# AttentionB: weight-group prefetch and hi/lo split rescheduled, with the subtraction moved from GpSimd to VectorE

A Trainium2 kernel in raw Bass, reviewed for correctness before it was run.

## The reference

~~~python
import numpy as np
import jax
import jax.numpy as jnp
def _softmax(x, axis=-1):
    return jax.nn.softmax(x, axis=axis)
def _gelu(x):
    return jax.nn.gelu(x, approximate=True)
def _silu(x):
    return jax.nn.silu(x)
def _sigmoid(x):
    return jax.nn.sigmoid(x)
def _layernorm(x, axis=-1, eps=1e-05):
    m = jnp.mean(x, axis=axis, keepdims=True)
    v = jnp.var(x, axis=axis, keepdims=True)
    return (x - m) / jnp.sqrt(v + eps)
def _scatter_add(tgt, idx, src, axis=0):
    return tgt.at[idx].add(src)
def _segment_sum(src, seg, n):
    return jax.ops.segment_sum(src, seg, n)
kernel_name = 'mk_sandwich_d1_jaxref_r8_a1e629'
def setup_inputs(seed: int=0):
    np.random.seed(seed)
    _w = jnp.asarray
    def _L0_attn_setup():
        import jax, jax.numpy as jnp
        import numpy as np
        D_MODEL = 256
        N_HEADS = 16
        D_HEAD = D_MODEL // N_HEADS
        key = jax.random.key(seed)
        ks = jax.random.split(key, 5)
        s = 0.02
        return {'x': jax.random.normal(ks[0], (4, 256, D_MODEL), dtype=jnp.float32), 'Wq': jax.random.normal(ks[1], (D_MODEL, D_MODEL), dtype=jnp.float32) * s, 'Wk': jax.random.normal(ks[2], (D_MODEL, D_MODEL), dtype=jnp.float32) * s, 'Wv': jax.random.normal(ks[3], (D_MODEL, D_MODEL), dtype=jnp.float32) * s, 'Wo': jax.random.normal(ks[4], (D_MODEL, D_MODEL), dtype=jnp.float32) * s}
    _L0_attn_in = _L0_attn_setup()
    def _L0_ffn_setup():
        import jax, jax.numpy as jnp
        import numpy as np
        H = 256
        NH = 32
        KVH = 4
        HD = 128
        E = 32
        TOPK = 8
        I = 128
        EPS = 1e-05
        THETA = 10000.0
        def _rmsnorm(x, w, eps=EPS):
            xf = x.astype(jnp.float32)
            var = jnp.mean(xf * xf, axis=-1, keepdims=True)
            return (w * (xf * jax.lax.rsqrt(var + eps))).astype(x.dtype)
        def _rope(x, pos):
            d = x.shape[-1]
            inv_freq = 1.0 / THETA ** (jnp.arange(0, d, 2, dtype=jnp.float32) / d)
            ang = pos.astype(jnp.float32)[:, None] * inv_freq[None, :]
            cos = jnp.cos(ang)[None, :, None, :]
            sin = jnp.sin(ang)[None, :, None, :]
            x1, x2 = jnp.split(x, 2, axis=-1)
            return jnp.concatenate([x1 * cos - x2 * sin, x1 * sin + x2 * cos], axis=-1)
        key = jax.random.key(seed)
        ks = jax.random.split(key, 16)
        s = 0.02
        n = lambda k, shape: jax.random.normal(k, shape, dtype=jnp.float32) * s
        return {'hidden_states': jax.random.normal(ks[0], (1, 64, H), dtype=jnp.float32), 'ln1_w': jnp.ones((H,), jnp.float32), 'ln2_w': jnp.ones((H,), jnp.float32), 'Wq': n(ks[1], (H, NH * HD)), 'Wk': n(ks[2], (H, KVH * HD)), 'Wv': n(ks[3], (H, KVH * HD)), 'Wo': n(ks[4], (NH * HD, H)), 'Wr': n(ks[5], (H, E)), 'expert_bias': jax.random.normal(ks[6], (E,), dtype=jnp.float32) * 0.1, 'Wg': n(ks[7], (E, H, I)), 'Wu': n(ks[8], (E, H, I)), 'Wd': n(ks[9], (E, I, H)), 'Wsg': n(ks[10], (H, I)), 'Wsu': n(ks[11], (H, I)), 'Wsd': n(ks[12], (I, H))}
    _L0_ffn_in = _L0_ffn_setup()
    _d = {'L0_attn_x': _L0_attn_in['x'], 'L0_attn_Wq': _L0_attn_in['Wq'], 'L0_attn_Wk': _L0_attn_in['Wk'], 'L0_attn_Wv': _L0_attn_in['Wv'], 'L0_attn_Wo': _L0_attn_in['Wo'], 'L0_ffn_ln1_w': _L0_ffn_in['ln1_w'], 'L0_ffn_ln2_w': _L0_ffn_in['ln2_w'], 'L0_ffn_Wq': _L0_ffn_in['Wq'], 'L0_ffn_Wk': _L0_ffn_in['Wk'], 'L0_ffn_Wv': _L0_ffn_in['Wv'], 'L0_ffn_Wo': _L0_ffn_in['Wo'], 'L0_ffn_Wr': _L0_ffn_in['Wr'], 'L0_ffn_expert_bias': _L0_ffn_in['expert_bias'], 'L0_ffn_Wg': _L0_ffn_in['Wg'], 'L0_ffn_Wu': _L0_ffn_in['Wu'], 'L0_ffn_Wd': _L0_ffn_in['Wd'], 'L0_ffn_Wsg': _L0_ffn_in['Wsg'], 'L0_ffn_Wsu': _L0_ffn_in['Wsu'], 'L0_ffn_Wsd': _L0_ffn_in['Wsd']}
    _x0 = _d['L0_attn_x']
    _d['L0_attn_x'] = jax.random.normal(jax.random.fold_in(jax.random.key(seed), 1), (4, 256, 256), dtype=_x0.dtype)
    del _x0
    return _d
def reference(L0_attn_x, L0_attn_Wq, L0_attn_Wk, L0_attn_Wv, L0_attn_Wo, L0_ffn_ln1_w, L0_ffn_ln2_w, L0_ffn_Wq, L0_ffn_Wk, L0_ffn_Wv, L0_ffn_Wo, L0_ffn_Wr, L0_ffn_expert_bias, L0_ffn_Wg, L0_ffn_Wu, L0_ffn_Wd, L0_ffn_Wsg, L0_ffn_Wsu, L0_ffn_Wsd):
    def _L0_attn_ref(x, Wq, Wk, Wv, Wo):
        import jax, jax.numpy as jnp
        import numpy as np
        D_MODEL = 256
        N_HEADS = 16
        D_HEAD = D_MODEL // N_HEADS
        B, T, D = x.shape
        H, Dh = (N_HEADS, D_HEAD)
        q = (x @ Wq.T).reshape(B, T, H, Dh).transpose(0, 2, 1, 3)
        k = (x @ Wk.T).reshape(B, T, H, Dh).transpose(0, 2, 1, 3)
        v = (x @ Wv.T).reshape(B, T, H, Dh).transpose(0, 2, 1, 3)
        scale = Dh ** (-0.5)
        scores = jnp.einsum('bhqd,bhkd->bhqk', q, k) * scale
        causal = jnp.tril(jnp.ones((T, T), dtype=bool))
        scores = jnp.where(causal, scores, -jnp.inf)
        attn = jax.nn.softmax(scores, axis=-1)
        out = jnp.einsum('bhqk,bhkd->bhqd', attn, v)
        out = out.transpose(0, 2, 1, 3).reshape(B, T, D)
        return out @ Wo.T
    def _L0_ffn_ref(hidden_states, ln1_w, ln2_w, Wq, Wk, Wv, Wo, Wr, expert_bias, Wg, Wu, Wd, Wsg, Wsu, Wsd):
        import jax, jax.numpy as jnp
        import numpy as np
        H = 256
        NH = 32
        KVH = 4
        HD = 128
        E = 32
        TOPK = 8
        I = 128
        EPS = 1e-05
        THETA = 10000.0
        def _rmsnorm(x, w, eps=EPS):
            xf = x.astype(jnp.float32)
            var = jnp.mean(xf * xf, axis=-1, keepdims=True)
            return (w * (xf * jax.lax.rsqrt(var + eps))).astype(x.dtype)
        def _rope(x, pos):
            d = x.shape[-1]
            inv_freq = 1.0 / THETA ** (jnp.arange(0, d, 2, dtype=jnp.float32) / d)
            ang = pos.astype(jnp.float32)[:, None] * inv_freq[None, :]
            cos = jnp.cos(ang)[None, :, None, :]
            sin = jnp.sin(ang)[None, :, None, :]
            x1, x2 = jnp.split(x, 2, axis=-1)
            return jnp.concatenate([x1 * cos - x2 * sin, x1 * sin + x2 * cos], axis=-1)
        B, S, _ = hidden_states.shape
        resid = hidden_states
        h = _rmsnorm(hidden_states, ln1_w)
        pos = jnp.arange(S)
        q = (h @ Wq).reshape(B, S, NH, HD)
        k = (h @ Wk).reshape(B, S, KVH, HD)
        v = (h @ Wv).reshape(B, S, KVH, HD)
        q = _rope(q, pos)
        k = _rope(k, pos)
        rep = NH // KVH
        k = jnp.repeat(k, rep, axis=2)
        v = jnp.repeat(v, rep, axis=2)
        scores = jnp.einsum('bqhd,bkhd->bhqk', q, k) / jnp.sqrt(jnp.float32(HD))
        causal = jnp.tril(jnp.ones((S, S), dtype=bool))
        scores = jnp.where(causal[None, None], scores, jnp.float32(-1000000000.0))
        attn = jax.nn.softmax(scores, axis=-1)
        o = jnp.einsum('bhqk,bkhd->bqhd', attn, v).reshape(B, S, NH * HD) @ Wo
        x = resid + o
        resid = x
        h = _rmsnorm(x, ln2_w)
        t = h.reshape(-1, H)
        T = t.shape[0]
        router_scores = jax.nn.sigmoid(t @ Wr)
        _, idx = jax.lax.top_k(router_scores + expert_bias[None, :], TOPK)
        w = jnp.take_along_axis(router_scores, idx, axis=1)
        w = w / jnp.sum(w, axis=-1, keepdims=True)
        wfull = jnp.zeros((T, E), jnp.float32).at[jnp.arange(T)[:, None], idx].set(w)
        g = jnp.einsum('th,ehi->tei', t, Wg)
        u = jnp.einsum('th,ehi->tei', t, Wu)
        act = jax.nn.silu(g) * u
        moe = jnp.einsum('tei,te,eih->th', act, wfull, Wd)
        shared = jax.nn.silu(t @ Wsg) * (t @ Wsu) @ Wsd
        return resid + (moe + shared).reshape(B, S, H)
    x = L0_attn_x
    x = x + _layernorm(_L0_attn_ref(_layernorm(x, axis=-1), L0_attn_Wq, L0_attn_Wk, L0_attn_Wv, L0_attn_Wo), axis=-1)
    x = x + _layernorm(_L0_ffn_ref(_layernorm(x, axis=-1), L0_ffn_ln1_w, L0_ffn_ln2_w, L0_ffn_Wq, L0_ffn_Wk, L0_ffn_Wv, L0_ffn_Wo, L0_ffn_Wr, L0_ffn_expert_bias, L0_ffn_Wg, L0_ffn_Wu, L0_ffn_Wd, L0_ffn_Wsg, L0_ffn_Wsu, L0_ffn_Wsd), axis=-1)
    return x
_drawn_inputs = setup_inputs
def setup_inputs(seed=0):
    import zlib
    import numpy as np
    out = dict(_drawn_inputs(seed))
    spreads = {'L0_ffn_ln1_w': (1.0, 0.6), 'L0_ffn_ln2_w': (1.0, 0.6)}
    factors = {'L0_ffn_Wq': 8.0,
     'L0_ffn_Wk': 8.0,
     'L0_ffn_Wr': 8.0,
     'L0_ffn_expert_bias': 8.0,
     'L0_ffn_Wg': 8.0,
     'L0_ffn_Wu': 8.0,
     'L0_ffn_Wd': 8.0,
     'L0_ffn_Wsg': 8.0,
     'L0_ffn_Wsu': 8.0,
     'L0_ffn_Wsd': 8.0}
    for name, (base, spread) in spreads.items():
        noise = np.random.default_rng([zlib.crc32(name.encode()), seed]).standard_normal(out[name].shape)
        drawn = base * np.exp(spread * noise) if base else spread * noise
        out[name] = jnp.asarray(drawn.astype(out[name].dtype))
    for name, factor in factors.items():
        out[name] = (out[name] * factor).astype(out[name].dtype)
    return out
~~~

## The kernel before

This version passed the check below.

Parts that the change does not touch are left out, as marked.

~~~python
from contextlib import ExitStack
import numpy as np
import concourse.bass as bass
from concourse import mybir
F32 = mybir.dt.float32
F32R = mybir.dt.float32r
BF16 = mybir.dt.bfloat16
ALU = mybir.AluOpType
ACT = mybir.ActivationFunctionType
AX = mybir.AxisListType.X
PART = 128
NB, SEQ, D = 4, 256, 256
NC = D // PART
NTT = SEQ // PART
NT = NB * NTT
SLOT = 2 * NC * SEQ
EPS = 1e-5
NEG = -1e30
HPI, PAIRS = 8, 4
PCOLS = PART + SEQ
A_HEADS, A_DH = 16, 16
A_ITS = NB * A_HEADS // HPI
A_QKV = 3 * HPI * A_DH
STACK = 64
KV, DH = 4, 128
B_ITS = NB * KV
B_QKV = HPI * DH + 2 * DH
B_WQ = NC * B_QKV
B_WO = HPI * D
B_W = B_WQ + B_WO
WQUART = B_W // 4
NE, TOPK, FF = 32, 8, 128
EW = 2 * NC * FF + D
def wait(eng, sem, value):
    if isinstance(value, int) and value <= 0:
        return
    eng.wait_ge(sem, value)
def three(nc, out, w_hi, w_lo, m_hi, m_lo, start, stop, skip=False):
    nc.tensor.matmul(out, w_lo, m_hi, start=start, stop=False, skip_group_check=skip)
    nc.tensor.matmul(out, w_hi, m_lo, start=False, stop=False, skip_group_check=skip)
    return nc.tensor.matmul(out, w_hi, m_hi, start=False, stop=stop, skip_group_check=skip)
class Machine:
# ... lines 43 to 51 left out
    def sb(self, name, shape, dt=F32, ctx=None):
        return (ctx or self.ctx).enter_context(self.nc.sbuf_tensor(self.tag + name, shape, dt))
    def sem(self, name, ctx=None):
        return (ctx or self.ctx).enter_context(self.nc.semaphore(self.tag + name))
class Norm:
    LN = (0,)
    RMS = (2,)
    LN_AND_RMS = (0, 1)
    def __init__(self, m, ctx, name, kinds=LN):
        self.m, self.kinds = m, kinds
        K = len(kinds)
# ... lines 63 to 72 left out
    def link(self, instruction):
        self.steps += 1
        instruction.then_inc(self.step, 1)
        return self.steps
    def moments(self, dve, b, tile, arrived=None):
        nc = self.m.nc
        lo, hi = NTT * b, NTT * (b + 1)
# ... lines 80 to 123 left out
class Turn:
    def __init__(self, m, ctx, name, src, dst, banks=(0, 1, 2, 3), weight=None):
        self.m, self.src, self.dst, self.weight, self.banks = m, src, dst, weight, banks
        self.rows_ready = m.sem(name + "_rows_ready", ctx=ctx)
# ... lines 128 to 130 left out
    def bank(self, b):
        return self.m.banks[:, self.banks[b], :].rearrange("p (c t) -> p c t", c=NC)
    def slot(self, b, part, c):
        at = b * SLOT + part * NC * SEQ + c * SEQ
        return self.dst[:, at:at + SEQ]
# ... lines 136 to 152 left out
    def vector(self, dve, b):
# ... lines 154 to 160 left out
        last.then_inc(self.lo_done, 1)
def pipeline(stages, between=None):
    for s in range(NB + max(lag for lag, _ in stages)):
        for lag, stage in stages:
# ... lines 165 to 168 left out
def prepare(m, dram):
    nc = m.nc
    m.tag = "pre_"
    with ExitStack() as ctx:
# ... lines 173 to 209 left out
        def _(pool):
            for buf in (m.ident, m.ident16, m.mask, m.mask_neg):
                nc.gpsimd.memset(buf[:], 0.0).then_inc(zeroed, 1)
            pool.wait_ge(zeroed, 4)
            for buf in (m.ident, m.ident16):
# ... lines 215 to 251 left out
        w_scale = [float(A_DH) ** -0.5, 1.0, 1.0, 1.0]
        def act_weights(act, i):
            act.wait_ge(w_turned, i + 1)
            dst, src = w_views(i, 0)
            nc.scalar.activation(dst, src, ACT.Copy, scale=w_scale[i]).then_inc(w_hi, 1)
        def act_rows(act, b):
            for t in range(NTT * b, NTT * (b + 1)):
# ... lines 259 to 261 left out
        def _(act):
# ... lines 263 to 276 left out
            nc.scalar.activation(m.rope_t[:], w_bank(0), ACT.Copy, scale=-1.0)
        def dve_weights(dve, i):
            dve.wait_ge(w_hi, i + 1)
            dst, src = w_views(i, 1)
            hi, _ = w_views(i, 0)
# ... lines 282 to 299 left out
class Attention:
    DRAIN = 5
    ITS = UNITS = 0
    UNROLL = 1
    LATE_NEXT = False
    POOL_NORMALISES = False
# ... lines 306 to 341 left out
    COPIED = 3
# ... lines 343 to 354 left out
    def bank_free(self, it, n):
        return n - 2 if isinstance(it, int) and it == 0 else n
    def pe_scores(self, pe, it, p, P):
        nc, m = self.m.nc, self.m
# ... lines 359 to 382 left out
    def stage(self, it, p, lag):
        P = PAIRS * it + p - lag
        if isinstance(P, int) and not 0 <= P < PAIRS * self.ITS:
            return None
        return it + (p - lag) // PAIRS, (p - lag) % PAIRS, P
    def early_unit(self, p, units):
        return self.schedule[p][0] if units and self.schedule[p] else None
    def late_unit(self, it, p, units):
        if p == 0:
            known = isinstance(it, int) and not 0 < it < self.ITS
            return None if known or len(self.schedule[-1]) < 2 else (it, self.schedule[-1][1])
        return (it + 1, self.schedule[p - 1][1]) if units and len(self.schedule[p - 1]) > 1 else None
    def slot_pe(self, pe, it, p, units=True):
        if now := self.stage(it, p, 0):
# ... lines 397 to 405 left out
        u = self.early_unit(p, units)
        if u is not None:
            self.pe_unit(pe, it + 1, u)
        if prob := self.stage(it, p, 2):
            self.pe_prob_t(pe, *prob[1:])
        if not self.LATE_NEXT and u is not None and len(self.schedule[p]) > 1:
            self.pe_unit(pe, it + 1, self.schedule[p][1])
    def act_exp(self, act, p, P):
# ... lines 414 to 430 left out
    def slot_act(self, act, it, p, units=True):
# ... lines 432 to 441 left out
        u = self.early_unit(p, units)
        if u is not None:
            self.act_unit(act, it + 1, u)
        if now and p == PAIRS - 1:
            self.act_values(act, it)
        if now and p == PAIRS - 2:
            self.act_weights(act, it)
    def dve_max(self, dve, p, P):
        nc, m = self.m.nc, self.m
# ... lines 451 to 458 left out
    def dve_normalise(self, dve, p, P):
# ... lines 460 to 465 left out
        for h in range(2):
            for t in range(NTT):
                lo, width = t * PART, (t + 1) * PART
                k = 2 * h + t
                row = self.prob[:, p, h, lo:lo + width]
                last = nc.vector.tensor_scalar(row, row, self.rsum[:, p, k:k + 1], None, ALU.mult)
        last.then_inc(self.prob_ready, 1)
    def pool_normalise(self, pool, p, P):
        wait(pool, self.rsum_ready, P + 1)
        rsum = self.rsum[:, p, :].rearrange("p (h t) -> p h t", h=2)
        for t in range(NTT):
            lo, width = t * PART, (t + 1) * PART
            rows = self.prob[:, p, :, lo:lo + width]
            last = self.m.nc.gpsimd.tensor_tensor(
                rows, rows, rsum[:, :, t:t + 1].to_broadcast([PART, 2, width]), ALU.mult)
        last.then_inc(self.prob_ready, 1)
# ... lines 482 to 486 left out
    def dve_add(self, dve, it):
        into = self.m.acc[:, bass.ds(self.batch(it) * (NTT * D), NTT * D)]
        wait(dve, self.w_done, self.projected(it))
        wait(dve, self.y_added, it + 1)
        self.m.nc.vector.tensor_tensor(into, self.m.y_ps[:], into, ALU.add).then_inc(self.y_added, 1)
    def slot_dve(self, dve, it, p, units=True):
# ... lines 493 to 499 left out
        if prob := self.stage(it, p, 3):
            self.dve_prob_t(dve, *prob[1:])
        if late and not self.LATE_NEXT:
            self.dve_unit(dve, *late)
        if before := self.stage(it, p, 1):
# ... lines 505 to 507 left out
        u = self.early_unit(p, units)
        if u is not None:
            self.dve_unit(dve, it + 1, u)
        if now and p == PAIRS - 1:
            self.dve_values(dve, it)
        if p == 0 and not (isinstance(it, int) and it < 2):
            self.dve_add(dve, it - 2)
    def run(self, eng, slot, middles, after=None):
        for it in range(2):
            for p in range(PAIRS):
                slot(eng, it, p)
        for first, last in middles:
            self.splitting = last <= self.ITS - NB
            with eng.Fori(first // self.UNROLL, last // self.UNROLL) as step:
                for k in range(self.UNROLL):
                    self.parity = k
                    for p in range(PAIRS):
                        slot(eng, step * self.UNROLL + k, p)
        for it in range(middles[-1][1], self.ITS):
            for p in range(PAIRS):
                slot(eng, it, p, units=it < self.ITS - 1)
        for k in range(self.DRAIN):
            P = PAIRS * self.ITS + k
            slot(eng, P // PAIRS, P % PAIRS, units=False)
            if after:
                after(k)
class AttentionA(Attention):
    ITS, UNITS = A_ITS, 4
    LATE_NEXT = True
    UNROLL = 2
    POOL_NORMALISES = True
# ... lines 539 to 572 left out
    def pe_unit(self, pe, it, u):
        nc, m = self.m.nc, self.m
        n = self.UNITS * it + u
        if u < NTT:
            self.wait_src(pe, it)
            wait(pe, self.unit_free, self.bank_free(it, n))
            for c in range(NC):
                last = three(nc, self.unit_bank(it, u)[:, 0:A_QKV], self.src(it, 0, c, u), self.src(it, 1, c, u),
                             self.weights(0, c, it % 2), self.weights(1, c, it % 2),
                             c == 0, c == NC - 1)
        else:
            wait(pe, self.stack_ready, NTT * (it + 1))
            wait(pe, self.unit_free, self.bank_free(it, n))
# ... lines 586 to 593 left out
    def pe_queries_t(self, pe, it, p, P):
        nc, m = self.m.nc, self.m
        wait(pe, self.stack_ready, NTT * (it + 1))
        wait(pe, self.qt_ready, P)
        par = it % 2 if isinstance(it, int) else (self.parity + (p == 0)) % 2
        for h in range(2):
            at = (2 * p + h) * PART - (STACK if h else 0)
            for t in range(NTT):
                last = nc.tensor.transpose(m.qt_ps[:, h * SEQ + t * PART:h * SEQ + (t + 1) * PART],
# ... lines 603 to 613 left out
    def pe_values(self, pe, it, p, P):
# ... lines 615 to 620 left out
        for h in range(2):
            head = 2 * p + h
            for k in range(NTT):
                width = SEQ - k * PART
                at = h * SEQ if k == 0 else 2 * SEQ + h * PART
                last = three(nc, m.o_ps[:, k * PART:SEQ],
                             self.v[:, 0, k, head, :], self.v[:, 1, k, head, :],
# ... lines 628 to 630 left out
    def pe_project(self, pe, it, p, P):
# ... lines 632 to 637 left out
        for t in range(NTT):
            last = three(nc, m.y_ps[:, t * D:(t + 1) * D],
                         self.ot[:, 0, t * PART:(t + 1) * PART], self.ot[:, 1, t * PART:(t + 1) * PART],
                         m.a_wo[:, bass.ds(at, D)], m.a_wo[:, bass.ds(at + NC * D, D)], True, True)
        last.then_inc(self.w_done, 1)
    def act_outputs(self, act, it, p, P):
        if p != PAIRS - 1:
            return
        wait(act, self.pv_done, P + 1)
        wait(act, self.w_done, it)
        self.m.nc.scalar.activation(self.ot[:, 0, :], self.m.o_ps[:, 0:SEQ],
                                    ACT.Copy).then_inc(self.o_hi, 1)
# ... lines 650 to 684 left out
    def dve_queries(self, dve, it, p, P):
        pass
    def act_weights(self, act, it):
        pass
    def stack_views(self, it, u):
# ... lines 690 to 695 left out
    def act_unit(self, act, it, u):
# ... lines 697 to 699 left out
        if u < NTT:
# ... lines 701 to 706 left out
            last.then_inc(self.stack_hi, 1)
        else:
            wait(act, self.s_full, 2 * PAIRS * (it - 1))
            nc.scalar.activation(self.keys(it, 2 * (u - NTT), 2 * SEQ), self.unit_bank(it, u)[:],
# ... lines 711 to 726 left out
    def build(self, dram):
# ... lines 728 to 731 left out
        def _(sp):
            def load(it, b):
                if not isinstance(it, int):
                    sp.wait_ge(self.unit_full, self.UNITS * (it - 1) + NTT)
                sp.dma_start(self.src_t[:].bitcast(F32), self.m.act_t[:, bass.ds(b * SLOT, SLOT)].bitcast(F32),
# ... lines 737 to 741 left out
            sp.wait_ge(self.src_loaded, 16 * (self.ITS - self.COPIED))
        @block.gpsimd
        def _(pool):
            nc.gpsimd.memset(m.acc[:], 0.0).then_inc(self.y_added, 1)
            for q in range(4):
                pool.wait_ge(self.w_raw_hi, q + 1)
                at = slice(q * WQUART, (q + 1) * WQUART)
                nc.gpsimd.tensor_tensor(m.b_w[:, B_W:2 * B_W][:, at], m.b_w_raw[:, at],
                                        m.b_w[:, at].bitcast(F32), ALU.subtract)
            self.run(pool, self.slot_pool, middles)
# ... lines 752 to 765 left out
            split_weights(0)
            self.act_unit(act, 0, 0)
            split_weights(1)
            self.act_unit(act, 0, 1)
            self.act_queries(act, 0, 0, 0)
            for u in range(NTT, self.UNITS):
                self.act_unit(act, 0, u)
            split_weights(2)
            split_weights(3)
            self.run(act, self.slot_act, middles)
            for b in range(NB - 1):
                m.norm_a.roots(act, b)
        @block.vector
        def _(dve):
            for u in range(self.UNITS):
                self.dve_unit(dve, 0, u)
            acc = m.acc[:].rearrange("p (t d) -> p t d", t=NT)
            def arrived(t):
                dve.wait_ge(self.y_added, 2 * (t // NTT + 1) + 1)
            def moments(k):
                if k < NB - 1:
                    m.norm_a.moments(dve, k, lambda t: acc[:, t, :], arrived)
            self.run(dve, self.slot_dve, middles, moments)
            for b in range(NB - 1):
                m.norm_a.factors(dve, b)
W_DMAS = 4
def group_weights(m, dram, g):
    q = HPI * DH
    raw_in = m.b_w_raw[:, 0:B_WQ].rearrange("p (c n) -> p c n", c=NC)
    raw_out = m.b_w_raw[:, B_WQ:B_W].rearrange("p (h n) -> p h n", h=HPI)
    wq, wk, wv = (dram[n].rearrange("(c p) n -> p c n", p=PART) for n in ("b_wq", "b_wk", "b_wv"))
    wo = dram["b_wo"].rearrange("(h p) n -> p h n", p=DH)
    return [(raw_in[:, :, 0:q], wq[:, :, bass.ds(g * q, q)]),
            (raw_in[:, :, q:q + DH], wk[:, :, bass.ds(g * DH, DH)]),
            (raw_in[:, :, q + DH:q + 2 * DH], wv[:, :, bass.ds(g * DH, DH)]),
            (raw_out, wo[:, bass.ds(g * HPI, HPI), :])]
class AttentionB(Attention):
    ITS = B_ITS
    STAGES = PAIRS * B_ITS
    POOL_NORMALISES = True
    KV0, KV1, KT = range(3)
    KV_AT = {0: KV0, 1: KV1}
    KT_AT = 3
    ROPE_AT = {1: KV0, 2: KV1}
    SWAPPED = 32
    def __init__(self, m, ctx):
        super().__init__(m, ctx, "b_")
        sb, sem = self.sb, self.sem
        self.w, self.w_raw = m.b_w, m.b_w_raw
        self.qt = sb("qt", [PART, PAIRS, 2, 2 * SEQ], F32R)
        work = sb("work", [PART, 6, 2 * SEQ])
        self.raw, self.swp, self.cos_part = (work[:, 2 * i:2 * i + 2, :] for i in range(3))
        self.k_raw = sb("k_raw", [PART, 2, DH])
        self.k_cos = sb("k_cos", [PART, 2, DH])
        self.k_sin = sb("k_sin", [PART, 2, DH])
        self.k_row = sb("k_row", [PART, NTT, DH])
        self.v_row = sb("v_row", [PART, 2 * NTT * DH])
        self.kt = sb("kt", [PART, 2 * 2 * SEQ], F32R)
        self.v = sb("v", [PART, 2, NTT, DH], F32R)
        self.ot = sb("ot", [PART, 2, 2, 2 * SEQ], F32R)
        self.w_loaded = sem("w_loaded")
        self.w_hi = sem("w_hi")
        self.w_ready = sem("w_ready")
        self.q_full = sem("q_full")
        self.raw_ready = sem("raw_ready")
        self.swapped = [sem(f"swapped{i}") for i in range(2)]
        self.cos_ready = sem("cos_ready")
        self.sin_ready = sem("sin_ready")
        self.q_added = sem("q_added")
        self.kv_full = sem("kv_full")
        self.k_raw_ready = sem("k_raw_ready")
        self.k_cos_ready = sem("k_cos_ready")
        self.k_sin_ready = sem("k_sin_ready")
        self.rotated = sem("rotated")
        self.kt_hi = sem("kt_hi")
        rows = self.prob[:].rearrange("p a h n -> p (a h n)")[:, 0:NT * D]
        self.join = Join(m, ctx, rows.rearrange("p (t d) -> p t d", t=NT))
        rows = work[:].rearrange("p a n -> p (a n)")[:, 0:NT * D].rearrange("p (t d) -> p t d", t=NT)
        self.norm2 = Norm(m, ctx, "rms", Norm.RMS)
        self.turn2 = Turn(m, ctx, "h2", rows, m.act_t, banks=(0, 1, 4, 5), weight=m.lnw[:, 1, :])
        self.e_loaded, self.e_hi = sem("e_loaded"), sem("e_hi")
    @staticmethod
    def batch(it):
        return it % NB
    def w_at(self, it, part, offset, n):
        at = (it // NB % 2) * (2 * B_W) + part * B_W + offset
        return self.w[:, at:at + n]
    def src(self, it, part, c, lo, n):
        at = self.batch(it) * SLOT + part * NC * SEQ + c * SEQ + lo
        return self.m.act_t[:, at:at + n]
    def q_bank(self, P):
        return self.m.o_ps if P == 1 else self.m.pj_ps
    def pe_queries(self, pe, P):
        nc, it, p = self.m.nc, P // PAIRS, P % PAIRS
# ... lines 860 to 863 left out
        for h in range(2):
            out = self.q_bank(P)[:, h * SEQ:(h + 1) * SEQ]
            for c in range(NC):
                at = c * B_QKV + (2 * p + h) * DH
                last = three(nc, out, self.w_at(it, 0, at, DH), self.w_at(it, 1, at, DH),
                             self.src(it, 0, c, 0, SEQ), self.src(it, 1, c, 0, SEQ), c == 0, c == NC - 1)
        last.then_inc(self.q_full, 1)
    def act_raw(self, act, P):
        wait(act, self.q_full, P + 1)
        wait(act, self.swapped[P % 2], self.SWAPPED * (P // 2))
        self.m.nc.scalar.activation(self.raw[:, P % 2, :], self.q_bank(P)[:], ACT.Copy).then_inc(self.raw_ready, 1)
# ... lines 875 to 891 left out
    def pool_rotate(self, pool, P):
        nc = self.m.nc
        wait(pool, self.swapped[P % 2], self.SWAPPED * (P // 2 + 1))
        sin = self.pairs_of(self.swp, P)
        nc.gpsimd.tensor_tensor(sin, sin, self.q_table(1), ALU.mult).then_inc(self.sin_ready, 1)
        wait(pool, self.cos_ready, P + 1)
        wait(pool, self.sin_ready, P + 1)
        total = self.cos_part[:, P % 2, :]
        nc.gpsimd.tensor_tensor(total, total, self.swp[:, P % 2, :], ALU.add).then_inc(self.q_added, 1)
    def act_queries(self, act, P):
        wait(act, self.q_added, P + 1)
# ... lines 903 to 910 left out
    def kv_bank(self, it, u):
        m = self.m
        return m.y_ps if it == 0 and u == self.KV1 else m.qt_ps
    def pe_kv(self, pe, it, u):
        nc = self.m.nc
# ... lines 916 to 959 left out
    def pool_kv(self, pool, it, u):
# ... lines 961 to 963 left out
        wait(pool, self.k_raw_ready, n)
        nc.gpsimd.tensor_tensor(halves(self.k_sin[:, u, :]), halves(self.k_raw[:, u, :])[:, ::-1, :],
                                halves(self.m.rope[:, 3, u, :]), ALU.mult).then_inc(self.k_sin_ready, 1)
        wait(pool, self.k_cos_ready, n)
        wait(pool, self.k_sin_ready, n)
        wait(pool, self.kv_full, 3 * it)
        nc.gpsimd.tensor_tensor(self.k_row[:, u, :], self.k_cos[:, u, :], self.k_sin[:, u, :],
                                ALU.add).then_inc(self.rotated, 1)
    def keys(self, it, part, n):
# ... lines 973 to 1038 left out
        later = m.o_ps[:].rearrange("p (h q) -> p h q", h=2)[:, :, PART:SEQ]
        tail = lambda part: pt(part)[:, 2 * SEQ:2 * PCOLS].rearrange("p (h q) -> p h q", h=2)
        last = three(nc, later, self.v[:, 0, 1, :], self.v[:, 1, 1, :], tail(0), tail(1), False, True)
        last.then_inc(self.pv_done, 1)
    def pe_project(self, pe, it, p, P):
        nc, m = self.m.nc, self.m
        wait(pe, self.o_ready, P + 1)
        if p == 0:
            wait(pe, self.y_added, it)
            wait(pe, self.w_ready, 4 * (it // NB) + 4)
        for h in range(2):
            for t in range(NTT):
                at = h * SEQ + t * PART
                o = lambda part: self.ot[:, p % 2, part, at:at + PART]
                row = B_WQ + (2 * p + h) * D
                last = three(nc, m.y_ps[:, t * D:(t + 1) * D], o(0), o(1), self.w_at(it, 0, row, D),
                             self.w_at(it, 1, row, D), p == 0 and h == 0 and t == 0,
                             p == PAIRS - 1 and h == 1 and t == NTT - 1, skip=True)
        last.then_inc(self.w_done, 1)
    def act_outputs(self, act, it, p, P):
        wait(act, self.pv_done, P + 1)
        wait(act, self.w_done, P - 1)
        self.m.nc.scalar.activation(self.ot[:, p % 2, 0, :], self.m.o_ps[:],
                                    ACT.Copy).then_inc(self.o_hi, 1)
    def dve_outputs(self, dve, it, p, P):
        wait(dve, self.o_hi, P + 1)
        self.m.nc.vector.tensor_tensor(self.ot[:, p % 2, 1, :], self.m.o_ps[:],
                                       self.ot[:, p % 2, 0, :].bitcast(F32),
                                       ALU.subtract).then_inc(self.o_ready, 1)
    def dve_add(self, dve, it):
        at = self.batch(it) * (NTT * D)
        into = self.m.acc[:, at:at + NTT * D]
        wait(dve, self.w_done, PAIRS * (it + 1))
        if it == 0:
            dve.wait_ge(self.join.f_ready, NB)
        wait(dve, self.y_added, it)
        self.m.nc.vector.tensor_tensor(into, self.m.y_ps[:], into, ALU.add).then_inc(self.y_added, 1)
    def quarter(self, it, part=None):
        q = (it % NB) * WQUART
        if part is None:
            return self.w_raw[:, q:q + WQUART]
        at = ((it // NB + 1) % 2) * (2 * B_W) + q + part * B_W
        return self.w[:, at:at + WQUART]
    def act_weights(self, act, it):
        wait(act, self.w_loaded, 16 * W_DMAS * (it // NB + 1))
        wait(act, self.w_done, PAIRS * (it - 2) + 1)
        self.m.nc.scalar.activation(self.quarter(it, 0), self.quarter(it), ACT.Copy).then_inc(self.w_hi, 1)
    def pool_weights(self, pool, it):
        wait(pool, self.w_hi, it + 1)
        self.m.nc.gpsimd.tensor_tensor(self.quarter(it, 1), self.quarter(it),
                                       self.quarter(it, 0).bitcast(F32),
                                       ALU.subtract).then_inc(self.w_ready, 1)
    def more_weights(self, it):
        return it < B_ITS - NB
    def at(self, P):
        return P // PAIRS, P % PAIRS, P
    def runs(self, P):
        return 0 <= P < self.STAGES
    def slot_pe(self, pe, P):
        it, p = P // PAIRS, P % PAIRS
        if self.runs(P):
            self.pe_scores(pe, *self.at(P))
        if it + 1 < self.ITS and p in self.KV_AT:
            self.pe_kv(pe, it + 1, self.KV_AT[p])
        if self.runs(P - 5):
            self.pe_project(pe, *self.at(P - 5))
        if self.runs(P - 4):
            self.pe_values(pe, *self.at(P - 4))
        if it + 1 < self.ITS and p == self.KT_AT:
            self.pe_kv(pe, it + 1, self.KT)
        if self.runs(P + 3):
            self.pe_queries(pe, P + 3)
        if self.runs(P - 2):
            self.pe_prob_t(pe, (P - 2) % PAIRS, P - 2)
    def slot_act(self, act, P):
        it, p = P // PAIRS, P % PAIRS
        if self.runs(P - 3):
            self.act_prob_t(act, (P - 3) % PAIRS, P - 3)
        if self.runs(P + 1):
            self.act_queries(act, P + 1)
        if self.runs(P):
            self.act_exp(act, p, P)
        if it + 1 < self.ITS and p in self.KV_AT:
            self.act_kv(act, it + 1, self.KV_AT[p])
        if self.runs(P - 4):
            self.act_outputs(act, *self.at(P - 4))
        if it + 1 < self.ITS and p == self.KT_AT:
            self.act_kv(act, it + 1, self.KT)
        if self.runs(P + 3):
            self.act_raw(act, P + 3)
        if self.runs(P) and p == PAIRS - 1:
            self.act_values(act, it)
        if p == PAIRS - 2 and self.more_weights(it):
            self.act_weights(act, it)
    def slot_dve(self, dve, P):
        it, p = P // PAIRS, P % PAIRS
        if self.runs(P):
            self.dve_max(dve, p, P)
        if self.runs(P - 3):
            self.dve_prob_t(dve, (P - 3) % PAIRS, P - 3)
        if self.runs(P + 1):
            self.dve_queries(dve, P + 1)
        if self.runs(P - 1):
            self.dve_normalise(dve, (P - 1) % PAIRS, P - 1)
        if it + 1 < self.ITS and p in self.KV_AT:
            self.dve_kv(dve, it + 1, self.KV_AT[p])
        if self.runs(P - 4):
            self.dve_outputs(dve, *self.at(P - 4))
        if it + 1 < self.ITS and p == self.KT_AT:
            self.dve_kv(dve, it + 1, self.KT)
        if self.runs(P + 3):
            self.dve_cos(dve, P + 3)
        if self.runs(P) and p == PAIRS - 1:
            self.dve_values(dve, it)
        if p == 0 and it >= 2:
            self.dve_add(dve, it - 2)
    def slot_pool(self, pool, P):
        it, p = P // PAIRS, P % PAIRS
        if self.runs(P - 1):
            self.pool_normalise(pool, (P - 1) % PAIRS, P - 1)
        if self.runs(P + 2):
            self.pool_rotate(pool, P + 2)
        if it + 1 < self.ITS and p in self.ROPE_AT:
            self.pool_kv(pool, it + 1, self.ROPE_AT[p])
        if p == PAIRS - 1 and self.more_weights(it):
            self.pool_weights(pool, it)
    TAIL = 7
    def slots(self, eng, slot, plan):
        for P in range(self.STAGES + self.TAIL):
            slot(eng, P)
            for stage, b in plan.get(P - self.STAGES, ()):
                stage(b)
    def build(self, dram):
        nc, m = self.m.nc, self.m
        block = self.ctx.enter_context(nc.Block())
        @block.sync
        def _(sp):
            def load_weights(g):
                wait(sp, self.w_ready, 4 * g)
                for dst, src in group_weights(m, dram, g):
                    sp.dma_start(dst, src).then_inc(self.w_loaded, 16)
            load_weights(1)
            for P in range(self.STAGES):
                slot = P - 3
                if slot > 0 and slot % (PAIRS * NB) == 0 and slot // (PAIRS * NB) < KV - 1:
                    load_weights(slot // (PAIRS * NB) + 1)
                self.sp_swap(sp, P)
            sp.wait_ge(self.w_ready, 4 * KV)
            for dst, src in expert_weights(m.e_w_raw, dram, 0):
                sp.dma_start(dst, src).then_inc(self.e_loaded, 16)
        @block.gpsimd
        def _(pool):
            pool.sem_inc(self.w_ready, 4)
            self.join.gpsimd(pool, 0)
            self.join.gpsimd(pool, 1)
            self.pool_kv(pool, 0, self.KV0)
            self.pool_kv(pool, 0, self.KV1)
            self.join.gpsimd(pool, 2)
            self.pool_rotate(pool, 0)
            self.join.gpsimd(pool, 3)
            self.pool_rotate(pool, 1)
            self.slots(pool, self.slot_pool, {})
            pool.wait_ge(self.e_hi, 1)
            nc.gpsimd.tensor_tensor(m.e_w[:, 1, :], m.e_w_raw, m.e_w[:, 0, :].bitcast(F32), ALU.subtract)
        @block.tensor
        def _(pe):
            turn = self.join.turn
            turn.tensor(pe, 0)
            pe.wait_ge(turn.lo_done, 1)
            self.pe_kv(pe, 0, self.KV0)
            turn.tensor(pe, 1)
            self.pe_kv(pe, 0, self.KV1)
            self.pe_queries(pe, 0)
            turn.tensor(pe, 2)
            self.pe_queries(pe, 1)
            turn.tensor(pe, 3)
            self.pe_kv(pe, 0, self.KT)
            self.pe_queries(pe, 2)
            pe.wait_ge(turn.lo_done, NB)
            def turn_h2(b):
                pe.wait_ge(*{0: (self.exp_done, 2 * self.STAGES),
                             1: (self.exp_done, 2 * self.STAGES),
                             2: (self.kt_ready, self.ITS),
                             3: (self.raw_ready, self.STAGES)}[b])
                self.turn2.tensor(pe, b)
            def route(b):
                pe.wait_ge(self.pt_ready, self.STAGES)
                pe.wait_ge(self.turn2.lo_done, b + 1)
                router_scores(m, b)
            self.slots(pe, self.slot_pe, {
                4: ((turn_h2, 0), (turn_h2, 1), (turn_h2, 2), (route, 0)),
                5: ((turn_h2, 3), (route, 1)), 6: ((route, 2),)})
        @block.scalar
        def _(act):
# ... lines 1233 to 1255 left out
            def expert_0(b):
                act.wait_ge(self.e_loaded, 16 * len(expert_weights(m.e_w_raw, dram, 0)))
                act.wait_ge(self.w_done, PAIRS * (self.ITS - NB))
                nc.scalar.activation(m.e_w[:, 0, :], m.e_w_raw, ACT.Copy).then_inc(self.e_hi, 1)
            self.slots(act, self.slot_act, {
# ... lines 1261 to 1287 left out
class Join:
# ... lines 1289 to 1314 left out
    def scalar(self, act):
# ... lines 1316 to 1326 left out
        return ((3, lambda b: self.turn.scalar(act, b)), (2, ffn_input),
                (1, lambda b: self.norm_f.roots(act, b)), (0, attention), (0, last_attention))
    def gpsimd(self, pool, b):
        m, norm = self.m, self.norm_f
        pool.wait_ge(norm.ready, b + 1)
        for t in range(NTT * b, NTT * (b + 1)):
            last = m.nc.gpsimd.tensor_scalar(self.acc[:, t, :], m.x[:, t, :],
                                             norm.factor[:, 0, t:t + 1], norm.shift[:, 0, t:t + 1],
                                             ALU.mult, ALU.add)
# ... lines 1336 to 1345 left out
UP = 2 * NC * FF
def expert_weights(raw, dram, e):
    gu_view = raw[:, 0:UP].rearrange("p (j c i) -> p j c i", j=2, c=NC)
    if isinstance(e, int) and e == 0:
        src = [dram[n].rearrange("(c p) i -> p c i", p=PART) for n in ("wsg", "wsu")]
        down = dram["wsd"]
    else:
        src = [dram[n][bass.ds(e - 1, 1), :, :].rearrange("e (c p) i -> p (e c) i", p=PART)
               for n in ("wg", "wu")]
        down = dram["wd"][bass.ds(e - 1, 1), :, :].rearrange("e p d -> p (e d)")
    return [(gu_view[:, 0, :, :], src[0]), (gu_view[:, 1, :, :], src[1]), (raw[:, UP:EW], down)]
def experts(m, dram):
# ... lines 1358 to 1361 left out
    with ExitStack() as ctx:
# ... lines 1363 to 1400 left out
        UP = 2 * NC * FF
# ... lines 1402 to 1406 left out
        def _(sp):
# ... lines 1408 to 1428 left out
            for b in range(NB):
                if b < NB - 1:
                    sp.wait_ge(added, b + 1)
                else:
                    sp.wait_ge(last_added, 1)
                sp.dma_start(dram["out"].rearrange("b (t p) d -> b p t d", p=PART)[b],
                             m.rows[:, NTT * b:NTT * (b + 1), :]).then_inc(out_done, 16)
            sp.wait_ge(out_done, 16 * NB)
        def pe_up(pe, e, n, par, between=None):
            H = 2 * e + n
# ... lines 1439 to 1449 left out
        def pe_down(pe, e, n, par, first=False, end=False):
            H = 2 * e + n
# ... lines 1452 to 1497 left out
        def act_hidden(act, e, n):
            H = 2 * e + n
# ... lines 1500 to 1502 left out
        def act_expert(act, e, par, k):
            act_silu(act, e, 0)
            if k is not None:
                act_split_up(act, e + 1, 1 - par, k)
            act_split_down(act, e, par)
# ... lines 1508 to 1511 left out
        def _(act):
# ... lines 1513 to 1530 left out
            act_expert(act, NE - 1, 1, NE // 2)
            act_expert(act, NE, 0, None)
            def output(b):
                for t in range(NTT * b, NTT * (b + 1)):
# ... lines 1535 to 1537 left out
        def pool_split_up(pool, e, par):
            wait(pool, up_hi, e + 1)
            nc.gpsimd.tensor_tensor(w[par][:, 1, 0:UP], w_raw[par][:, 0:UP],
                                    w[par][:, 0, 0:UP].bitcast(F32), ALU.subtract).then_inc(up_ready, 1)
        def pool_split_down(pool, e, par):
            wait(pool, dn_hi, e + 1)
            nc.gpsimd.tensor_tensor(w[par][:, 1, UP:EW], w_raw[par][:, UP:EW],
                                    w[par][:, 0, UP:EW].bitcast(F32), ALU.subtract).then_inc(dn_ready, 1)
        def pool_expert(pool, e, par, more=True):
            if more:
                pool_split_up(pool, e + 1, 1 - par)
            pool_split_down(pool, e, par)
        @block.gpsimd
        def _(pool):
            nc.gpsimd.memset(share[0][:], 1.0).then_inc(ones_ready, 1)
            pool.sem_inc(up_ready, 1)
            pool.sem_inc(dn_ready, 1)
# ... lines 1555 to 1560 left out
            for b in range(NB - 1):
                pool.wait_ge(ln_done, b + 1)
                rows = slice(NTT * b, NTT * (b + 1))
                nc.gpsimd.tensor_tensor(m.rows[:, rows, :], m.rows[:, rows, :], m.x[:, rows, :],
                                        ALU.add).then_inc(added, 1)
        def dve_gate(dve, e, n, par):
            H = 2 * e + n
# ... lines 1568 to 1571 left out
        def dve_hidden(dve, e, n):
            H = 2 * e + n
# ... lines 1574 to 1576 left out
        def dve_split(dve, e, n):
            H = 2 * e + n
# ... lines 1579 to 1581 left out
        def dve_expert(dve, e, par, k):
            if k is None:
                wait(dve, ones_ready, 1)
            else:
                wait(dve, share_loaded[par], 16 * k)
            for n in range(2):
# ... lines 1588 to 1617 left out
        def _(dve):
            dve_route(dve)
            dve_expert(dve, 0, 0, None)
            with dve.Fori(0, NE // 2 - 1) as j:
                for k in range(2):
# ... lines 1623 to 1625 left out
            def total(b):
                dve.wait_ge(down_done, steps if b < NB // 2 else steps + 1)
                rows = slice(NTT * b, NTT * (b + 1))
                nc.vector.tensor_tensor(acc[:, rows, :], sums[:, rows, :], acc[:, rows, :],
# ... lines 1630 to 1643 left out
def program(nc, dram):
    with ExitStack() as ctx:
        m = Machine(nc, ctx)
        m.banks = ctx.enter_context(nc.psum_tensor("banks", [PART, 8, 512], F32))
# ... lines 1648 to 1683 left out
_NAMES = {
# ... lines 1685 to 1697 left out
def kernel(**inputs):
# ... lines 1699 to 1702 left out
    for name, source in _NAMES.items():
        a = np.ascontiguousarray(inputs[source])
        arrays["in_" + name] = a
        dram[name] = nc.dram_tensor("in_" + name, a.shape, F32, kind="ExternalInput").ap()
    arrays["rope"] = rope_tables()
    dram["rope"] = nc.dram_tensor("rope", arrays["rope"].shape, F32, kind="ExternalInput").ap()
    dram["gates"] = nc.dram_tensor("gates", (NE, NT * PART), F32, kind="Internal").ap()
    dram["out"] = nc.dram_tensor("out", (NB, SEQ, D), F32, kind="ExternalOutput").ap()
# ... lines 1711 to 1714 left out
~~~

## The change

AttentionB works through four weight groups. While one group computes, the next is loaded into a raw buffer and split by quarters into high and low parts in the other half of `m.b_w`. The change spreads the four quarters over slots 1, 4, 7 and 10 of each 16-slot group, and moves the low-part subtraction from GpSimd to VectorE one slot later. It replaces the old `w_done` guard with waits that cover the readers a quarter displaces. It also issues the next load three slots earlier, because the raw buffer now empties sooner.

~~~diff
--- before.py
+++ after.py
@@ -807,8 +807,9 @@
     KV_AT = {0: KV0, 1: KV1}
     KT_AT = 3
     ROPE_AT = {1: KV0, 2: KV1}
     SWAPPED = 32
+    SPLIT_AT = {1: 0, 4: 1, 7: 2, 10: 3}
     def __init__(self, m, ctx):
         super().__init__(m, ctx, "b_")
         sb, sem = self.sb, self.sem
         self.w, self.w_raw = m.b_w, m.b_w_raw
@@ -1080,17 +1081,21 @@
         at = ((it // NB + 1) % 2) * (2 * B_W) + q + part * B_W
         return self.w[:, at:at + WQUART]
     def act_weights(self, act, it):
         wait(act, self.w_loaded, 16 * W_DMAS * (it // NB + 1))
-        wait(act, self.w_done, PAIRS * (it - 2) + 1)
+        wait(act, self.q_full, PAIRS * NB * (it // NB))
+        if it % NB >= 2:
+            wait(act, self.w_done, PAIRS * NB * (it // NB))
         self.m.nc.scalar.activation(self.quarter(it, 0), self.quarter(it), ACT.Copy).then_inc(self.w_hi, 1)
-    def pool_weights(self, pool, it):
-        wait(pool, self.w_hi, it + 1)
-        self.m.nc.gpsimd.tensor_tensor(self.quarter(it, 1), self.quarter(it),
+    def dve_weights(self, dve, it):
+        wait(dve, self.w_hi, it + 1)
+        self.m.nc.vector.tensor_tensor(self.quarter(it, 1), self.quarter(it),
                                        self.quarter(it, 0).bitcast(F32),
                                        ALU.subtract).then_inc(self.w_ready, 1)
-    def more_weights(self, it):
-        return it < B_ITS - NB
+    def quarter_at(self, P):
+        g, slot = P // (PAIRS * NB), P % (PAIRS * NB)
+        split = self.SPLIT_AT.get(slot)
+        return None if split is None or not 0 <= g < KV - 1 else NB * g + split
     def at(self, P):
         return P // PAIRS, P % PAIRS, P
     def runs(self, P):
         return 0 <= P < self.STAGES
@@ -1127,10 +1132,10 @@
         if self.runs(P + 3):
             self.act_raw(act, P + 3)
         if self.runs(P) and p == PAIRS - 1:
             self.act_values(act, it)
-        if p == PAIRS - 2 and self.more_weights(it):
-            self.act_weights(act, it)
+        if (q := self.quarter_at(P)) is not None:
+            self.act_weights(act, q)
     def slot_dve(self, dve, P):
         it, p = P // PAIRS, P % PAIRS
         if self.runs(P):
             self.dve_max(dve, p, P)
@@ -1151,18 +1156,18 @@
         if self.runs(P) and p == PAIRS - 1:
             self.dve_values(dve, it)
         if p == 0 and it >= 2:
             self.dve_add(dve, it - 2)
+        if (q := self.quarter_at(P - 1)) is not None:
+            self.dve_weights(dve, q)
     def slot_pool(self, pool, P):
         it, p = P // PAIRS, P % PAIRS
         if self.runs(P - 1):
             self.pool_normalise(pool, (P - 1) % PAIRS, P - 1)
         if self.runs(P + 2):
             self.pool_rotate(pool, P + 2)
         if it + 1 < self.ITS and p in self.ROPE_AT:
             self.pool_kv(pool, it + 1, self.ROPE_AT[p])
-        if p == PAIRS - 1 and self.more_weights(it):
-            self.pool_weights(pool, it)
     TAIL = 7
     def slots(self, eng, slot, plan):
         for P in range(self.STAGES + self.TAIL):
             slot(eng, P)
@@ -1179,10 +1184,10 @@
                     sp.dma_start(dst, src).then_inc(self.w_loaded, 16)
             load_weights(1)
             for P in range(self.STAGES):
                 slot = P - 3
-                if slot > 0 and slot % (PAIRS * NB) == 0 and slot // (PAIRS * NB) < KV - 1:
-                    load_weights(slot // (PAIRS * NB) + 1)
+                if slot > 0 and slot % (PAIRS * NB) == 13 and slot // (PAIRS * NB) < KV - 2:
+                    load_weights(slot // (PAIRS * NB) + 2)
                 self.sp_swap(sp, P)
             sp.wait_ge(self.w_ready, 4 * KV)
             for dst, src in expert_weights(m.e_w_raw, dram, 0):
                 sp.dma_start(dst, src).then_inc(self.e_loaded, 16)
~~~

## The check

The check is the build for the chip, then a run in the instruction-level simulator with its race detector on. The run must end, and the outputs must be finite and agree with the reference within bounds. The ways it can end:

A. it passes
B. a data race: two accesses to the same memory (SBUF, PSUM or DRAM) that nothing orders, a PSUM bank conflict among them
C. a semaphore race: a wait that different increments can meet, or an increment or clear that is not ordered with a wait and can change what the wait sees
D. deadlock or hang: instructions wait on each other for ever, whether the build finds the cycle, the simulator stops, or the run times out
E. NaN or inf turns up in an output or on the way
F. wrong values: finite, but they differ from the reference by more than the check allows
G. a read of memory that was never written or still holds another tile's data, or an access out of bounds
H. the build refuses the kernel: no space, an operand or instruction that the hardware rules do not allow, or a check of the builder such as low-precision accumulation
I. the chip stops the program with an error

## The review, before the run

**Overwriting a half that PE still reads (highest risk).** Group g's slots write half `(g+1) % 2`, last used by group g-1.
- The sizes are B_QKV = 1280, B_WQ = 2560, B_W = 4608 and WQUART = 1152. Quarters 0 and 1 cover [0, 2304), which is Q/K/V only. Quarter 2 covers [2304, 3456), both Q/K/V and Wo. Quarter 3 is Wo only.
- `wait(act, self.q_full, PAIRS * NB * (it // NB))` asks for 16g, which `pe_queries(16g-1)` supplies at PE slot 16g-4. The last `pe_kv` projections of group g-1 run at slots 16g-8 and 16g-7, earlier in PE order, so K/V columns are covered too.
- Quarters 2 and 3 add `w_done >= 16g`, supplied by `pe_project(16g-1)` at PE slot 16g+4. The split comes at 16g+7 or later.
- For g = 0 both new waits are zero and are skipped. The old code had `w_done >= 1` and `>= 5` for quarters 2 and 3. `act_outputs(P-4)` comes earlier in the same ACT slot and waits `w_done >= 2` at slot 7 and `>= 5` at slot 10, so no ordering is lost.

**Raw buffer.** A load writes it; ACT and then VectorE read it. The next load waits `w_ready >= 4*g`, which VectorE raises after its read, itself behind `w_hi`. ACT waits `w_loaded >= 64(g+1)`. The following load cannot start until all four quarters have passed that wait, so its increments cannot meet it early.

**Counts.**
- `quarter_at` yields 3 × 4 = 12 quarters. P = -1 gives slot 15, hence None; g = 3 is excluded.
- `w_ready` runs 4 + 12 = 16, matching `sp.wait_ge(self.w_ready, 4 * KV)`.
- Loads: the prologue loads group 1. Then slot = 13 (P = 16) loads group 2 and slot = 29 (P = 32) loads group 3. Slot 45 fails `< KV - 2`.

**Two engines raising `w_ready`.** GpSimd adds 4 at the start; VectorE now adds ones. These are ordered: the `sem_inc`, SP's wait for 4, the DMA, `w_loaded`, ACT, `w_hi`, VectorE. No wait can be met by a different mixture. Quarters still finish in order 0 to 3, so PE thresholds keep their meaning.

**Deadlock.**
- VectorE at slots 2, 5, 8, 11 waits on ACT at slots 1, 4, 7, 10. Nothing in those ACT slots needs a later VectorE slot.
- SP at P = 16 blocks before `sp_swap(16)` for `w_ready >= 8`, given by VectorE slot 11. That slot needs swaps only up to P = 12, which SP has already issued.
- ACT slot 17 waits for load 2. SP reaches it after `sp_swap(15)`, whose raw copy ACT makes at slot 12. The g = 2 trip has the same distances.
- PE first uses group 1 weights in `pe_kv(4, KV0)` at slot 12. By then VectorE slot 11 can have finished all four quarters, earlier than in the old schedule.

**Expert handoff.** `expert_0` still waits `w_done >= 48`. VectorE's low writes for group 2 reach that point through `w_ready`, PE's wait and `w_done`. GpSimd then follows `e_hi`. The raw reload waits for all 16.

**Operands and numerics.** The subtraction is the same, with SBUF inputs both starting at partition 0, so the Trainium skill's VectorE hang over inputs in different quadrants does not apply. VectorE already writes an F32R output in `dve_outputs`. Shared-port contention with GpSimd costs time only. There is no new buffer, PSUM bank or uninitialised read.

**Least trusted place.** The `w_ready` thresholds in the omitted lines of `pe_kv` and `pe_queries`. The old schedule limits them: quarter 3 finished at GpSimd slot 15, so a wait for 8 at PE slot 12 would have deadlocked before. Any threshold that passed then is met at least as early now.

Chances: A 93%, B 2.5%, C 1%, D 2%, E 0.2%, F 0.7%, G 0.2%, H 0.3%, I 0.1%.
Forecast: A.

## The result

The version passed the check. It also gave the right result on a Trainium2 chip.

## An earlier try

An earlier version of this change failed with a data race:

~~~text
RaceCondition: Single-core race (core 0)
WRITE(b_w_raw) without proper synchronization with prior op WRITE(b_w_raw) that updates b_w_loaded to 16, but this WRITE only waited on b_w_loaded >= 0. Both are SDMA packets (numbered per (queue, engine) ring, over the whole run, in the order their producers registered them): prior is packets on HWDGE queue of SP (qSPDynamicHW) engines 0,1,2,3,4,5,6,7,8,9,10,11,12,13,14,15 (#22 on engine 0); current is packets on HWDGE queue of SP (qSPDynamicHW) engines 0,1,2,3,4,5,6,7,8,9,10,11,12,13,14,15 (#26 on engine 0): same ring (engine 0), but no packet from #22 up to (not including) #26 carries DMB o [cut]
Prior Instruction I-2848 :  SP DMACopy wait:S[b_w_ready]>=4 out=[dt.float32@b_w_raw_set:[[4608, 128], [1280, 2], [1, 1024]]] in=[dt.float32@in_b_wq_set+1024:[[4096, 128], [524288, 2], [1, 1024]]] queue=qSPDynamicHW mode=Copy oob_is_err=True cce_op=AluOpType.bypass single_packet=False ant_dge_precooked=True  update:S[b_w_loaded]+=16
[cut]
~~~

From that version to this one:

~~~diff
--- before.py
+++ after.py
@@ -1179,19 +1179,19 @@
         @block.sync
         def _(sp):
             def load_weights(g):
                 wait(sp, self.w_ready, 4 * g)
                 for dst, src in group_weights(m, dram, g):
                     sp.dma_start(dst, src).then_inc(self.w_loaded, 16)
             load_weights(1)
             for P in range(self.STAGES):
                 slot = P - 3
-                if slot % (PAIRS * NB) == 13 and slot // (PAIRS * NB) < KV - 2:
+                if slot > 0 and slot % (PAIRS * NB) == 13 and slot // (PAIRS * NB) < KV - 2:
                     load_weights(slot // (PAIRS * NB) + 2)
                 self.sp_swap(sp, P)
             sp.wait_ge(self.w_ready, 4 * KV)
             for dst, src in expert_weights(m.e_w_raw, dram, 0):
                 sp.dma_start(dst, src).then_inc(self.e_loaded, 16)
         @block.gpsimd
         def _(pool):
             pool.sem_inc(self.w_ready, 4)
             self.join.gpsimd(pool, 0)
~~~

## Why

**The load schedule, which the earlier try decides.** The two versions differ only in `slot > 0 and`. SP's loop starts at `P` = 0, so `slot = P - 3` starts at -3. In Python, -3 % 16 is 13 and -3 // 16 is -1, so without the guard the test is true at once and calls `load_weights(-1 + 2)`, group 1 again.

The prologue's `load_weights(1)` has just issued the same four DMAs. The repeat waits only for `w_ready` >= 4, which already let the first load through. Nothing then orders the two writes of `b_w_raw`.

The report agrees. Its prior instruction waits `S[b_w_ready]>=4`, which is 4 * 1, and reads `in_b_wq_set+1024`, which is `g * q` with g = 1 and q = 1024. The current packet had waited on `b_w_loaded >= 0` only. Both sat on SP's queue. The skill's page "DMA: Bandwidth & Descriptors" says that a shared engine or queue does not order one DMA's writes before another's.

The old test compared with 0, so slot -3 could not match; the guard excluded slot 0, where `load_weights(1)` would also have been repeated. Against 13 the guard excludes `P` = 0. With it the loads are group 1 in the prologue, group 2 at `P` = 16 and group 3 at `P` = 32; slot 45 fails `< KV - 2`.

A repeat would also have added 64 to `w_loaded`. ACT's wait for 128 could then have passed before group 2 landed. That is reasoned, not run.

**Raw buffer reuse.** Load g waits `w_ready` >= 4g. GpSimd gives 4 and VectorE one per quarter, after its read of the raw quarter. Load 2 therefore waits for four splits and load 3 for eight. The expert load waits `4 * KV` = 16, which is 4 + 12.

**Overwriting the other half of `m.b_w`.** ACT waits `q_full` >= 16g before any quarter, and `w_done` >= 16g before quarters 2 and 3, the only ones that touch Wo. The last project of group g-1 is at PE slot 16g+4; quarter 2 comes at 16g+7.

ACT's order already implies both waits. In slot 16g+1, `act_raw(16g+4)` has waited for `q_full` >= 16g+5. In slot 16g+7, `act_outputs` has waited for `w_done` >= 16g+2. VectorE's write follows through `w_hi`.

**Progress.** In SP's code the load at `P` = 16 stands before `sp_swap(16)`, and it waits for `w_ready` = 8. That value comes from VectorE's slot 11, after `dve_cos(14)`. ACT's `act_raw(14)` needs swaps through stage 12, which SP has already issued.

The earlier load depends on the new split schedule. In the old one the fourth quarter came at the end of GpSimd's slot 15, after `pool_rotate(17)`, which waits for swap 17. A load at `P` = 16 would have stood ahead of that swap and waited for an increment behind it: a deadlock by this count, not run.

**Thresholds on PE.** `pe_project` waits `4 * (it // NB) + 4`, which is 4 plus four splits per earlier group. The new split order keeps quarters 0 to 3 in sequence, so that count still means a whole group.

**Not settled.** No run leaves out either new ACT wait, so their redundancy is only counted. The omitted lines of `pe_kv` and `pe_queries`, and what else may have used the second half of `m.b_w` before group 0's splits, are covered only by the pass.

## On a chip

The check is a simulator run, but this version also gave the right result on a Trainium2 chip, so correctness there has been tried. No timing from either run is shown, so whether the new schedule is faster remains open. The skill's SBUF page says that a VectorE instruction with two SBUF inputs contends with a GpSimd instruction that reads SBUF, so moving the subtraction may cost GpSimd time.

## The review in hindsight

The forecast was right. It rested on counting `w_ready` as 4 + 12 = 16 and checking each displaced reader: 16g on `q_full` for the Q/K/V columns, and 16g on `w_done` for the two quarters that reach Wo. The deadlock step at `P` = 16 also holds, since VectorE's slot 11 needs only swaps that SP has already issued.

There is one real flaw, in the step that lists loads: "Then slot = 13 (P = 16) loads group 2 and slot = 29 (P = 32) loads group 3. Slot 45 fails `< KV - 2`." It closes the upper end and never evaluates the first trips. At `P` = 0 the slot is -3, whose remainder modulo 16 is 13, and only `slot > 0` stops a second load of group 1.

The review made the matching check for `quarter_at` ("P = -1 gives slot 15, hence None") but not here. As written, its load count would have read the same for the earlier try, which raced.

The least trusted place was put in the omitted PE thresholds. The runs point to the SP load condition instead. The shown wait in `pe_project`, which is not one of the omitted ones, is 4 per earlier group plus 4.

## What to carry to other kernels

When a loop's trigger is moved to another remainder, evaluate the condition on the first trips as well as the last: in Python a negative index has a non-negative remainder modulo a positive number and can match. A guard written for the old remainder may still be the only thing that stops a duplicate under the new one, on a different trip. A DMA issued twice into one buffer can be a write-write race even on one queue: check what makes the second wait for the first's completion.
